# A change to a kernel

A Trainium2 kernel in Tile for eight cores. Each change is traced through the code before it is run; then its result is given, and at the end why.

## The inputs

From the reference program:

~~~python
kernel_name = 'mk_adaln_d1_jaxref_r8_604416'
~~~

The reference program's inputs, by name, type and shape, before any split over the cores:

~~~text
L0_attn_x: bfloat16 [32, 256, 128]
L0_attn_w_qkv: bfloat16 [384, 128]
L0_attn_b_qkv: bfloat16 [384]
L0_attn_w1_write: bfloat16 [64, 128]
L0_attn_w2_write: bfloat16 [64, 128]
L0_attn_w1_read: bfloat16 [64, 128]
L0_attn_w2_read: bfloat16 [64, 128]
L0_attn_w_out: bfloat16 [128, 128]
L0_attn_b_out: bfloat16 [128]
L0_attn_decay_logits: bfloat16 [16]
L0_attn_bias_scale: bfloat16 [16]
L0_ffn_Wg: bfloat16 [128, 8]
L0_ffn_W1: bfloat16 [8, 128, 256]
L0_ffn_W2: bfloat16 [8, 128, 256]
L0_ffn_W3: bfloat16 [8, 256, 128]
L0_c: bfloat16 [32, 128]
L0_wmod: bfloat16 [128, 768]
~~~

## The kernel

This version passes the check below.

~~~python
from concourse import mybir
import concourse.bass as bass
A = mybir.AluOpType
AF = mybir.ActivationFunctionType
AX = mybir.AxisListType
F = mybir.dt.float32
BF = mybir.dt.bfloat16
HF = mybir.dt.float16
SH = ("core_a", "core_b", "hbm")
def input_shard_spec():
    return {"L0_attn_x": (SH, None, None), "L0_c": (SH, None)}
def bcast(ap, axis, n):
    ap = ap.unsqueeze(axis)
    shape = list(ap.shape)
    shape[axis] = n
    return ap.to_broadcast(shape)
def kernel(tc, ins, outs):
    nc = tc.nc
    V, S, G, T = nc.vector, nc.scalar, nc.gpsimd, nc.tensor
    NB = 4
    x_d = ins["L0_attn_x"]
    out_v = outs[0].rearrange("(r b) (p n) d -> b p r (n d)", r=8, n=2)
    from contextlib import ExitStack
    with ExitStack() as es:
        cp = es.enter_context(tc.sbuf_pool(name="const", bufs=1))
        wk = es.enter_context(tc.sbuf_pool(name="work", bufs=2))
        big = es.enter_context(tc.sbuf_pool(name="big", bufs=3))
        dr = es.enter_context(tc.tile_pool(name="dram", bufs=1, space=bass.MemoryType.DRAM))
        ET = mybir.EngineType
        ms = es.enter_context(ExitStack())
        ms.enter_context(tc.manual_schedule(engines={ET.PE, ET.Activation, ET.DVE, ET.Pool, ET.SP}))
        x = cp.tile([128, NB, 2, 128], BF, name="x")
        def load_x(eng, b0, b1):
            eng.dma_start(out=x[:, b0:b1].rearrange("p b n d -> p b (n d)"), in_=x_d[b0:b1].rearrange("b (p n) d -> p b (n d)", n=2))
        c_sb = cp.tile([4, 128], BF, name="c_sb")
        wmod = cp.tile([128, 768], BF, name="wmod")
        wraw = cp.tile([128, 5, 128], BF, name="wraw")
        load_x(nc.sync, 0, 1)
        S.dma_start(out=c_sb[:], in_=ins["L0_c"][:, :])
        S.dma_start(out=wmod[:], in_=ins["L0_wmod"][:, :])
        S.preload_act_table_set("natural_log_exp_and_others")
        G.dma_start(out=wraw[:, 0:3, :], in_=ins["L0_attn_w_qkv"].rearrange("(s p) d -> p s d", p=128))
        for i, nm in enumerate(["w1_read", "w2_read", "w1_write", "w2_write"]):
            nc.sync.dma_start(out=wraw[64 * (i % 2):64 * (i % 2) + 64, 3 + i // 2, :], in_=ins["L0_attn_" + nm][:, :])
        bq = cp.tile([128, 384], BF, name="bq")
        V.memset(bq[:], 0.0)
        nc.sync.dma_start(out=bq[0:1, :], in_=ins["L0_attn_b_qkv"][:].unsqueeze(0))
        dl = cp.tile([128, 2, 16], BF, name="dl")
        nc.sync.dma_start(out=dl[:, 0, :], in_=ins["L0_attn_decay_logits"][:].partition_broadcast(128))
        nc.sync.dma_start(out=dl[:, 1, :], in_=ins["L0_attn_bias_scale"][:].partition_broadcast(128))
        load_x(nc.sync, 1, 4)
        woT = cp.tile([128, 128], BF, name="woT")
        nc.sync.dma_start_transpose(woT[:].unsqueeze(1), ins["L0_attn_w_out"][:, :])
        bout = cp.tile([1, 128], BF, name="bout")
        wg = cp.tile([128, 8], BF, name="wg")
        w1 = cp.tile([128, 8, 256], BF, name="w1")
        w2 = cp.tile([128, 8, 256], BF, name="w2")
        w3 = cp.tile([128, 8, 2, 128], BF, name="w3")
        gbo = cp.tile([128, NB, 128], HF, name="gbo")
        tieb = cp.tile([128, 8], F, name="tieb")
        mhalf = cp.tile([128, 2], F, name="mhalf")
        euler = cp.tile([128, 2], F, name="euler")
        nc.sync.dma_start(out=bout[:], in_=ins["L0_attn_b_out"][:].unsqueeze(0))
        nc.sync.dma_start(out=wg[:], in_=ins["L0_ffn_Wg"][:, :])
        nc.sync.dma_start(out=w3[:].rearrange("p e k d -> p (e k) d"), in_=ins["L0_ffn_W3"].rearrange("e (k p) d -> p (e k) d", p=128))
        ident = cp.tile([128, 128], BF, name="ident")
        G.memset(ident[:].bitcast(F), 0.0)
        G.affine_select(ident[:], ident[:], pattern=[[1, 128]], compare_op=A.not_equal, fill=1.0, base=0, channel_multiplier=-1)
        epst = cp.tile([128, 1], F, name="epst")
        V.memset(epst[:], 1e-5)
        onesb = cp.tile([128, 1], BF, name="onesb")
        V.memset(onesb[:], 1.0)
        row0 = cp.tile([128, 128], HF, name="row0")
        V.memset(row0[:], 0.0)
        V.memset(row0[0:1, :], 1.0)
        hT = [cp.tile([128, 257], HF, name=f"hT{b}") for b in range(NB)]
        for b in range(NB):
            V.memset(hT[b][:, 0:1], 0.0)
        identh = cp.tile([128, 128], HF, name="identh")
        K2 = [cp.tile([128, 8, 128], BF, name=f"K2_{i}") for i in range(2)]
        x1 = [cp.tile([128, 2, 128], F, name=f"x1_{b}") for b in range(NB)]
        h2T = [cp.tile([128, 256], HF, name=f"h2T{b}") for b in range(NB)]
        hw = [cp.tile([128, 8, 256], BF, name=f"hw{b}") for b in range(NB)]
        ys = [cp.tile([128, 256], BF, name=f"ys{b}") for b in range(NB)]
        ev = [cp.tile([128, 8, 256], BF, name=f"ev{b}") for b in range(NB)]
        WB = [cp.tile([128, 8, 256], BF, name=f"wb{i}") for i in range(2)]
        gab = cp.tile([128, NB, 2, 128], F, name="gab")
        wo = cp.tile([128, NB, 128], HF, name="wo")
        mod = cp.tile([128, 6, 4], F, name="mod")
        wqkvT = cp.tile([128, 384], BF, name="wqkvT")
        wl = cp.tile([128, 2, 2, 6, 16], BF, name="wl")
        fac = cp.tile([128, 2, 2, 16], F, name="fac")
        wmf = cp.tile([128, 2, 128], F, name="wmf")
        scT = cp.tile([128, 4], F, name="scT")
        scb = cp.tile([128, 4], BF, name="scb")
        rcs = cp.tile([128, NB + 1, 32], F, name="rcs")
        oki = cp.tile([1, 1], mybir.dt.int32, name="oki")
        with tc.psum_pool(name="psU", bufs=1) as pu, tc.psum_pool(name="psA", bufs=1) as ps:
            def mt(shape, dt, name, tag="p"):
                return ps.tile(shape, dt, name=name, tag=tag, bufs={"p": 2, "z": 1}[tag])
            def stats(src, mv, n):
                st = wk.tile([128, n, 6], F, name="st", bufs=3)
                for i in range(n):
                    V.bn_stats(st[:, i, :], src[:, i, :])
                for i in range(n):
                    V.bn_aggr(mv[:, i, :], st[:, i, :])
            xn = [cp.tile([128, 2, 128], HF, name=f"xn{b}") for b in range(NB)]
            mv1 = cp.tile([128, NB, 2, 2], F, name="mv1")
            rs1 = cp.tile([128, NB, 2], F, name="rs1")
            nm1 = cp.tile([128, NB, 2], F, name="nm1")
            def norm1(b0, b1, E):
                for b in range(b0, b1):
                    stats(x[:, b], mv1[:, b], 2)
                rs, nm = rs1[:, b0:b1].rearrange("p b n -> p (b n)"), nm1[:, b0:b1].rearrange("p b n -> p (b n)")
                mv = mv1[:, b0:b1].rearrange("p b n s -> p (b n) s")
                if b0:
                    yield
                S.activation(rs, mv[:, :, 1], AF.Ln, bias=epst[:])
                S.activation(rs, rs, AF.Exp, scale=-0.5)
                yield
                V.scalar_tensor_tensor(nm, mv[:, :, 0], -1.0, rs, op0=A.mult, op1=A.mult)
                for b in range(b0, b1):
                    for n in range(2):
                        E.tensor_scalar(xn[b][:, n, :], x[:, b, n, :], rs1[:, b, n:n + 1], nm1[:, b, n:n + 1], op0=A.mult, op1=A.add)
                yield
            ctp = mt([128, 4], BF, "ctp")
            T.transpose(ctp[:], c_sb[:], ident[0:4, 0:4])
            ce = cp.tile([128, 4], F, name="ce")
            S.activation(ce[:], ctp[:], AF.Exp, scale=-1.0)
            n0 = norm1(0, 1, V)
            next(n0)
            V.tensor_scalar_add(ce[:], ce[:], 1.0)
            V.reciprocal(ce[:], ce[:])
            V.tensor_tensor(scb[:], ctp[:], ce[:], op=A.mult)
            V.tensor_tensor(scT[:], ctp[:], ce[:], op=A.mult)
            next(n0)
            mp = mt([128, 6, 4], F, "mp", "z")
            for j in (0, 1, 3, 4):
                T.matmul(mp[:, j, :], lhsT=wmod[:, j * 128:(j + 1) * 128], rhs=scb[:], start=True, stop=True)
            tl = mt([128, 2, 128], BF, "tl")
            for i in range(2):
                T.transpose(tl[:, i, :], wraw[:, 3 + i, :], ident[:])
            mpv = mp[:].rearrange("p (a j) b -> p a j b", a=2)
            mov = mod[:].rearrange("p (a j) b -> p a j b", a=2)
            V.tensor_copy(mov[:, :, 0, :], mpv[:, :, 0, :])
            V.tensor_scalar_add(mov[:, :, 1, :], mpv[:, :, 1, :], 1.0)
            for rw in range(2):
                src = tl[:, rw, :].rearrange("p (w h c) -> p w c h", w=2, c=4)
                for w in range(2):
                    (S.copy if rw else V.tensor_copy)(wl[:, rw, w, 0:4, :], src[:, w])
                    (S.copy if rw else V.tensor_copy)(wl[:, rw, w, 4:6, :], src[:, w, 1:3, :])
            def w_qkv():
                tp = mt([128, 3, 128], BF, "tp", "z")
                for i in range(3):
                    T.transpose(tp[:, i, :], wraw[:, i, :], ident[:])
                S.mul(wqkvT[:, 0:128], tp[:, 0, :], 8 ** -0.5)
                S.copy(wqkvT[:, 128:384], tp[:, 1:3, :].rearrange("p a b -> p (a b)"))
            qtok = [cp.tile([128, 2, 2112], BF, name=f"qtok{i}") for i in range(2)]
            ktok = [cp.tile([128, 2, 8, 128], BF, name=f"ktok{i}") for i in range(2)]
            vtok = [cp.tile([128, 2, 16, 9], HF, name=f"vtok{b}") for b in range(NB)]
            msk = cp.tile([128, 2, 64], BF, name="msk")
            pos = cp.tile([128, 2], F, name="pos")
            G.iota(pos[:], pattern=[[128, 2]], base=-128, channel_multiplier=1, allow_small_or_imprecise_dtypes=True)
            def zero_tok(i):
                for kb in range(2):
                    G.memset(qtok[i][:, kb, 0:2048].rearrange("p (h x) -> p h x", x=128)[:, :, 0:64].bitcast(F), 0.0)
                    G.memset(ktok[i][:, kb, :, 0:64].bitcast(F), 0.0)
            def mask_tok(i, E, kbs=(0, 1)):
                cpy = S.copy if E is S else E.tensor_copy
                for kb in kbs:
                    cpy(qtok[i][:, kb, 0:2048].rearrange("p (h x) -> p h x", x=128)[:, :, 64:128], bcast(msk[:, 0], 1, 16))
                    cpy(ktok[i][:, kb, :, 64:128], bcast(msk[:, 1], 1, 8))
            G.memset(msk[:], 0.0)
            G.memset(msk[:, 1, 0:31], 1.0)
            G.affine_select(msk[:, 0, 0:31], msk[:, 0, 0:31], pattern=[[-4, 31]], compare_op=A.is_ge, fill=-1e36, base=-4, channel_multiplier=1)
            G.affine_select(msk[:, 1, 0:31], msk[:, 1, 0:31], pattern=[[-4, 31]], compare_op=A.is_ge, fill=0.0, base=-4, channel_multiplier=1)
            for j in range(4):
                G.affine_select(msk[:, 0, 31:63], msk[:, 0, 31:63], pattern=[[-4, 32]], compare_op=A.not_equal, fill=2.0 ** (-34 * (j - 2)), base=-j, channel_multiplier=1)
                G.affine_select(msk[:, 1, 31:63], msk[:, 1, 31:63], pattern=[[-4, 32]], compare_op=A.not_equal, fill=-2.0 ** (17 + 34 * (j - 2)), base=-j, channel_multiplier=1)
            zero_tok(0)
            for b in range(NB):
                G.memset(vtok[b][:, :, :, 8:9], 1.0)
            for i in range(2):
                G.memset(K2[i][64:128].rearrange("p i x -> p (i x)").bitcast(F), 0.0)
            lnd = cp.tile([128, 16], F, name="lnd")
            lnc = cp.tile([128, 16], F, name="lnc")
            arg = cp.tile([128, 2, 2, 16], F, name="arg")
            def decay():
                V.tensor_scalar_max(lnd[:], dl[:, 0, :], -40.0)
                S.activation(lnd[:], lnd[:], AF.Exp, scale=-1.0)
                S.activation(lnd[:], lnd[:], AF.Ln, bias=1.0)
                yield
                V.tensor_scalar_min(lnc[:], lnd[:], 0.51)
                yield
                for kb in range(2):
                    G.tensor_scalar(arg[:, kb, 0, :], lnc[:], pos[:, kb:kb + 1], -1.0, op0=A.mult, op1=A.mult)
                    G.tensor_scalar(arg[:, kb, 1, :], lnc[:], pos[:, kb:kb + 1], 1.0, op0=A.mult, op1=A.mult)
                S.activation(fac[:], arg[:], AF.Exp)
                yield
                V.tensor_tensor(fac[:, :, 0, :], fac[:, :, 0, :], bcast(dl[:, 1, :], 1, 2), op=A.mult)
                yield
            def guard_decay():
                G.tensor_scalar(rcs[:, NB, 0:16], lnd[:], 1e20 / 0.51, 1e-20, op0=A.mult, op1=A.add)
                G.tensor_copy(rcs[:, NB, 16:32], rcs[:, NB, 0:16])
            def late_setup():
                V.tensor_copy(identh[:], ident[:])
                G.memset(mhalf[:], -0.5)
                G.memset(euler[:], 2.718281828459045)
                G.iota(tieb[:], pattern=[[1, 8]], base=0, channel_multiplier=0, allow_small_or_imprecise_dtypes=True)
                G.tensor_scalar(tieb[:], tieb[:], -1e-6, 0.0, op0=A.mult, op1=A.add)
                G.memset(gbo[:].bitcast(F), 0.0)
                S.copy(wmf[:], wmod[:].rearrange("p (a j d) -> p a j d", a=2, j=3)[:, :, 2])
                yield
                gp = mt([4, 2, 128], F, "gp", "z")
                for i in range(2):
                    T.matmul(gp[:, i, :], lhsT=scT[:], rhs=wmf[:, i], start=True, stop=True)
                yield
                gm = cp.tile([4, 2, 128], F, name="gm")
                gs = cp.tile([4, 2, 128], F, name="gs")
                gv = cp.tile([4, 2, 128], F, name="gv")
                V.tensor_scalar(gs[:], gp[:], 0.0, 2.0, op0=A.is_ge, op1=A.mult)
                S.copy(gv[:], gp[:])
                V.scalar_tensor_tensor(gm[:], gv[:], -1.0, gv[:], op0=A.mult, op1=A.max)
                V.tensor_scalar_max(gm[:], gm[:], 0.25)
                V.scalar_tensor_tensor(gm[:], gs[:], -1.0, gm[:], op0=A.add, op1=A.mult)
                yield
                gd = dr.tile([4, 256], F, name="gd")
                G.dma_start(out=gd[:], in_=gm[:].rearrange("b a d -> b (a d)"))
                yield
                G.dma_start(out=gab[:].rearrange("p b a d -> p (b a d)"), in_=gd[:].rearrange("b x -> (b x)").partition_broadcast(128))
                for _ in range(3):
                    yield
                G.tensor_tensor(gbo[0:1], gab[0:1, :, 0, :], bcast(bout[:], 1, NB), op=A.mult)
                V.tensor_tensor(wo[:], gab[:, :, 0, :], bcast(woT[:], 1, NB), op=A.mult)
                yield
            res = {}
            def q_(v, o):
                return v[..., o:o + 8]
            def proj(b, kb, P, qkv, tag):
                cur = hT[b][:, 1 + 128 * kb:129 + 128 * kb]
                prv = hT[b][:, 128 * kb:128 + 128 * kb]
                pb = mt([128, 2, 6, 2, 16], F, "pb", tag)
                pbv = pb[:].rearrange("p w c r h -> p (w c) r h")
                T.matmul(pbv[:, :, 0, :], lhsT=cur, rhs=wl[:, 0].rearrange("p w c h -> p (w c h)"), start=True, stop=True)
                T.matmul(pbv[:, 6:12, 1, :], lhsT=cur, rhs=wl[:, 1, 1].rearrange("p c h -> p (c h)"), start=True, stop=True)
                T.matmul(pbv[:, 0:6, 1, :], lhsT=prv, rhs=wl[:, 1, 0].rearrange("p c h -> p (c h)"), start=True, stop=True)
                S.copy(P[:].rearrange("p w c k r h -> p (w c) k (r h)")[:, :, kb, :], pbv.rearrange("p w r h -> p w (r h)"))
                pa = mt([128, 384], F, "pa", tag)
                T.matmul(pa[:], lhsT=cur, rhs=wqkvT[:], start=True, stop=False)
                T.matmul(pa[:], lhsT=row0[:], rhs=bq[:], start=False, stop=True)
                if kb == 0:
                    V.tensor_copy(qkv[:, kb, :], pa[:])
                else:
                    S.copy(qkv[:, kb, :], pa[:])
            def phase_p(b):
                E = V
                xp = mt([128, 256], F, "xp")
                xpv = xp[:].rearrange("p (q n) -> p n q", n=2)
                for n in range(2):
                    T.matmul(xpv[:, n, :], lhsT=xn[b][:, n, :], rhs=ident[:], start=True, stop=True)
                if b == 0:
                    w_qkv()
                yield
                V.tensor_scalar(hT[b][:, 1:257], xp[:], mod[:, 1, b:b + 1], mod[:, 0, b:b + 1], op0=A.mult, op1=A.add)
                if b == 0:
                    V.tensor_scalar_mul(bq[0:1, 0:128], bq[0:1, 0:128], 8 ** -0.5)
                yield
                q, k, v = qtok[b % 2], ktok[b % 2], vtok[b]
                P = wk.tile([128, 2, 6, 2, 2, 16], BF, name="P")
                qkv = wk.tile([128, 2, 384], F, name="qkv")
                qv = q[:].rearrange("p k (w y) -> p k w y", w=2)[:, :, :, 0:1024].rearrange("p k w (i x) -> p k w i x", x=128)
                kv = k[:, :, :, 0:64].rearrange("p k i (w x) -> p k w i x", w=2)
                q5 = qkv[:, :, 0:128].rearrange("p k (w i e) -> p k w i e", w=2, e=8)
                k5 = qkv[:, :, 128:256].rearrange("p k (w i e) -> p k w i e", w=2, e=8)
                def split(kb, what="hl"):
                    cpy = S.copy if b == 0 and kb == 1 else G.tensor_copy
                    if "h" in what:
                        for w in range(2):
                            cpy(qv[:, kb, w, :, 0:16].rearrange("p i (r e) -> p i r e", r=2), bcast(q5[:, kb, w], 2, 2))
                            cpy(kv[:, kb, w].rearrange("p i (r e) -> p i r e", r=4)[:, :, 0:3:2, :], bcast(k5[:, kb, w], 2, 2))
                    if "l" not in what:
                        return
                    G.tensor_tensor(q_(qv[:, kb], 16), q5[:, kb], q_(qv[:, kb], 0), op=A.subtract)
                    G.tensor_tensor(q_(kv[:, kb], 8), k5[:, kb], q_(kv[:, kb], 0), op=A.subtract)
                for kb in range(2):
                    proj(b, kb, P, qkv, "p")
                    yield
                p1 = P[:, 0].rearrange("p c k r h -> p c (k r h)")
                p2 = P[:, 1].rearrange("p c k r h -> p c (k r h)")
                L = wk.tile([128, 6, 64], BF, name="L")
                Y = wk.tile([128, 6, 64], BF, name="Y")
                split(0)
                V.tensor_tensor(Y[:, 0:3], p1[:, 1:4], bcast(p2[:, 0], 1, 3), op=A.mult)
                V.tensor_tensor(Y[:, 3:6], p1[:, 3:6], p2[:, 2:5], op=A.mult)
                V.tensor_tensor(L[:, 0:3], bcast(p1[:, 0], 1, 3), p2[:, 1:4], op=A.mult)
                V.tensor_tensor(L[:, 3:6], p1[:, 2:5], p2[:, 3:6], op=A.mult)
                if b < 2:
                    yield
                V.tensor_tensor(L[:], L[:], Y[:], op=A.subtract)
                V.tensor_tensor(Y[:], L[:], L[:], op=A.mult)
                split(1, "hl" if b else "h")
                if b < 2:
                    yield
                if b == 0:
                    split(1, "l")
                ss = wk.tile([128, 64], F, name="ss")
                V.tensor_reduce(ss[:], Y[:].rearrange("p c m -> p m c"), axis=AX.X, op=A.add)
                V.tensor_scalar_max(ss[:], ss[:], 1e-24)
                yield
                S.activation(ss[:], ss[:], AF.Ln)
                S.activation(ss[:], ss[:], AF.Exp, scale=-0.5)
                qk = wk.tile([128, 2, 16, 8], F, name="qk")
                qf = qkv[:, :, 0:128].rearrange("p k (h e) -> p k h e", e=8)
                kf = qkv[:, :, 128:256].rearrange("p k (h e) -> p k h e", e=8)
                V.tensor_tensor(qk[:], qf, kf, op=A.mult)
                yield
                g = wk.tile([128, 2, 2, 16], F, name="g")
                V.tensor_tensor(g[:].rearrange("p k r h -> p (k r h)"), ss[:], fac[:].rearrange("p k r h -> p (k r h)"), op=A.mult)
                Lv = L[:].rearrange("p c (k r w i) -> p k r w i c", k=2, r=2, w=2)
                gv_ = g[:].rearrange("p k r (w i) -> p k r w i", w=2)
                Q = wk.tile([128, 2, 16, 128], BF, name="Q", bufs=3)
                K = wk.tile([128, 2, 8, 128], BF, name="K", bufs=3)
                vd = wk.tile([128, 32, 9], BF, name="vd")
                res[b] = (Q, K, vd)
                for kb in range(2):
                    V.tensor_tensor(kv[:, kb, :, :, 24:27], Lv[:, kb, 1, :, :, 3:6], bcast(gv_[:, kb, 1], 3, 3), op=A.mult)
                    V.tensor_tensor(kv[:, kb, :, :, 27:30], Lv[:, kb, 1, :, :, 0:3], bcast(gv_[:, kb, 1], 3, 3), op=A.mult)
                    V.tensor_tensor(qv[:, kb, :, :, 24:30], Lv[:, kb, 0], bcast(gv_[:, kb, 0], 3, 6), op=A.mult)
                nc.sync.dma_start_transpose(K[:, 0], k[:, 0].rearrange("p i x -> p (i x)"))
                nc.sync.dma_start_transpose(Q[:, 0, 0:8], q[:, 0, 0:1024])
                nc.sync.dma_start_transpose(Q[:, 0, 8:16], q[:, 0, 1024:2048])
                nc.sync.dma_start_transpose(Q[:, 1], q[:, 1, 0:2048])
                nc.sync.dma_start_transpose(K[:, 1], k[:, 1].rearrange("p i x -> p (i x)"))
                yield
                pd = wk.tile([128, 32], F, name="pd")
                V.tensor_reduce(pd[:], qk[:].rearrange("p k h e -> p (k h) e"), axis=AX.X, op=A.add)
                V.tensor_scalar(pd[:], pd[:], -80.0, 80.0, op0=A.max, op1=A.min)
                V.tensor_copy(v[:, :, :, 0:8], qkv[:, :, 256:384].rearrange("p k (h e) -> p k h e", e=8))
                yield
                S.activation(pd[:], pd[:], AF.Exp)
                yield
                G.tensor_tensor(vd[:], v[:].rearrange("p k h e -> p (k h) e"), bcast(pd[:], 2, 9), op=A.mult)
                yield
                V.tensor_copy(K2[b % 2][0:64], K[0:64, 0])
                yield
            TY = ((0, 0), (0, 1), (1, 1))
            su, pt = {}, {}
            def a_su(s):
                b, ty, h0 = s // 6, s % 6 // 2, 8 * (s % 2)
                Q, K, vd = res[b]
                kb, qb = TY[ty]
                ks = K2[b % 2] if ty == 1 else K[:, kb]
                u = su[s] = pu.tile([128, 8, 128], F, name="su", offset=4096 * (s % 2))
                for m in range(8):
                    T.matmul(u[:, m, :], lhsT=ks[:, m, :], rhs=Q[:, qb, h0 + m, :], start=m % 4 == 0, stop=m % 4 == 3, skip_group_check=True)
            def a_exp(s):
                p = pt[s] = big.tile([128, 8, 128], BF, name="pt", bufs=4)
                S.activation(p[:].rearrange("p m q -> p (m q)"), su.pop(s)[:].rearrange("p m q -> p (m q)"), AF.Exp)
            def a_pv(s):
                b, ty, h0 = s // 6, s % 6 // 2, 8 * (s % 2)
                kb, qb = TY[ty]
                if s % 6 == 0:
                    vd = res[b][2]
                    op = res[b, "op"] = ps.tile([128, 2, 16, 9], F, name="op", tag="op", bufs=1)
                    T.matmul(op[:].rearrange("p k h e -> p (k h e)"), lhsT=ident[:], rhs=vd[:].rearrange("p m e -> p (m e)"), start=True, stop=False, skip_group_check=True)
                op, p = res[b, "op"], pt.pop(s)
                for m in range(8):
                    T.matmul(op[:, qb, h0 + m, :], lhsT=p[:, m, :], rhs=vtok[b][:, kb, h0 + m, :], start=False, stop=s % 6 == 5 and m == 7, skip_group_check=True)
            def phase_z(b):
                op = res[b, "op"]
                om = op[:].rearrange("p k h e -> p (k h) e")
                rc = rcs[:, b]
                V.reciprocal(rc, om[:, :, 8])
                o = wk.tile([128, 2, 128], HF, name="o")
                V.tensor_tensor(o[:].rearrange("p k (h e) -> p (k h) e", e=8), om[:, :, 0:8], bcast(rc, 2, 8), op=A.mult)
                yield
                to = mt([128, 2, 128], HF, "to", "z")
                for kb in range(2):
                    T.transpose(to[:, kb, :], o[:, kb, :], identh[:])
                oT = wk.tile([128, 256], HF, name="oT")
                V.tensor_copy(oT[:], to[:].rearrange("p k t -> p (k t)"))
                yield
                wp = mt([128, 2, 128], F, "wp", "z")
                for n in range(2):
                    T.matmul(wp[:, n, :], lhsT=row0[:], rhs=gbo[:, b, :], start=True, stop=False)
                    T.matmul(wp[:, n, :], lhsT=oT[:].rearrange("p (q n) -> p n q", n=2)[:, n, :], rhs=wo[:, b, :], start=False, stop=True)
                V.tensor_tensor(x1[b][:], wp[:], x[:, b], op=A.add)
                mv = wk.tile([128, 2, 2], F, name="mv")
                rs = wk.tile([128, 2], F, name="rs")
                nm = wk.tile([128, 2], F, name="nm")
                stats(x1[b], mv, 2)
                yield
                if b < NB - 1:
                    S.activation(rs[:], mv[:, :, 1], AF.Ln, bias=epst[:])
                    S.activation(rs[:], rs[:], AF.Exp, scale=-0.5)
                else:
                    G.tensor_scalar(rs[:], mv[:, :, 1], 1.0, 1e-5, op0=A.mult, op1=A.add)
                    G.tensor_tensor(rs[:], rs[:], mhalf[:], op=A.pow)
                V.scalar_tensor_tensor(nm[:], mv[:, :, 0], -1.0, rs[:], op0=A.mult, op1=A.mult)
                xn2 = wk.tile([128, 2, 128], HF, name="xn2")
                for n in range(2):
                    V.tensor_scalar(xn2[:, n, :], x1[b][:, n, :], rs[:, n:n + 1], nm[:, n:n + 1], op0=A.mult, op1=A.add)
                yield
                th = mt([128, 2, 128], HF, "th", "z")
                for n in range(2):
                    T.transpose(th[:, n, :], xn2[:, n, :], identh[:])
                V.tensor_scalar(h2T[b][:], th[:].rearrange("p n t -> p (n t)"), mod[:, 4, b:b + 1], mod[:, 3, b:b + 1], op0=A.mult, op1=A.add)
                yield
                lp = mt([128, 2, 8], F, "lp", "z")
                for n in range(2):
                    T.matmul(lp[:, n, :], lhsT=h2T[b][:, 128 * n:128 * n + 128], rhs=wg[:], start=True, stop=True)
                lg = wk.tile([128, 2, 8], F, name="lg")
                V.tensor_tensor(lg[:], lp[:], bcast(tieb[:], 1, 2), op=A.add)
                mx = wk.tile([128, 2, 8], F, name="mx")
                for n in range(2):
                    V.max(mx[:, n, :], lg[:, n, :])
                ed = wk.tile([128, 2], F, name="ed")
                V.tensor_tensor(ed[:], mx[:, :, 1], mx[:, :, 0], op=A.subtract)
                yield
                if b < NB - 1:
                    S.activation(ed[:], ed[:], AF.Exp)
                else:
                    G.tensor_tensor(ed[:], euler[:], ed[:], op=A.pow)
                k1 = wk.tile([128, 2, 8], F, name="k1")
                k2 = wk.tile([128, 2, 8], F, name="k2")
                V.tensor_tensor(k2[:], lg[:], mx[:, :, 1:2].to_broadcast([128, 2, 8]), op=A.is_ge)
                V.tensor_tensor(k1[:], lg[:], mx[:, :, 0:1].to_broadcast([128, 2, 8]), op=A.is_ge)
                wt = wk.tile([128, 3, 2], F, name="wt")
                V.tensor_scalar_add(wt[:, 0], ed[:], 1.0)
                V.reciprocal(wt[:, 0], wt[:, 0])
                V.tensor_tensor(wt[:, 1], ed[:], wt[:, 0], op=A.mult)
                V.tensor_tensor(wt[:, 2], wt[:, 0], wt[:, 1], op=A.subtract)
                cw = wk.tile([128, 2, 8], BF, name="cw")
                V.tensor_tensor(k2[:], k2[:], bcast(wt[:, 1], 2, 8), op=A.mult)
                V.tensor_tensor(k1[:], k1[:], bcast(wt[:, 2], 2, 8), op=A.mult)
                V.tensor_tensor(cw[:], k1[:], k2[:], op=A.add)
                yield
                tcw = mt([8, 2, 128], BF, "tcw", "z")
                for n in range(2):
                    T.transpose(tcw[:, n, :], cw[:, n, :], ident[:])
                cwT = wk.tile([8, 256], BF, name="cwT")
                V.tensor_copy(cwT[:], tcw[:].rearrange("p n t -> p (n t)"))
                cd = dr.tile([8, 256], BF, name=f"cd{b}")
                nc.sync.dma_start(out=cd[:], in_=cwT[:])
                for _ in range(3):
                    yield
                wb = WB[b % 2]
                nc.sync.dma_start(out=wb[:].rearrange("p e t -> p (e t)"), in_=cd[:].rearrange("e t -> (e t)").partition_broadcast(128))
                res[b, "wb"] = wb
                if b < NB - 1:
                    for _ in range(4):
                        yield
                    scale_h(b)
                    yield
            def scale_h(b):
                G.tensor_tensor(hw[b][:], res[b, "wb"][:], bcast(h2T[b][:], 1, 8), op=A.mult)
            M, U = {}, {}
            H = [[cp.tile([128, 2, 256], BF, name=f"{nm}{i}") for nm in ("silu", "hh")] for i in range(3)]
            def m_uv(j):
                if j < 2:
                    U[j] = pu.tile([128, 2, 256], F, name="u", offset=4096 * j), pu.tile([128, 2, 256], F, name="v", offset=4096 * j + 2048)
                uv(j, *U[j % 2])
            def uv(j, u, v):
                b, e = j // 8, j % 8
                for m in range(2):
                    T.matmul(u[:, m, :], lhsT=w1[:, e, 128 * m:128 * m + 128], rhs=h2T[b][:], start=True, stop=True)
                for m in range(2):
                    T.matmul(v[:, m, :], lhsT=w2[:, e, 128 * m:128 * m + 128], rhs=hw[b][:, e, :], start=True, stop=True)
            def m_act(j):
                act(*U[j % 2], *H[j % 3])
            def act(u, v, sl, hh):
                S.activation(sl[:], u[:], AF.Silu)
                V.tensor_tensor(hh[:], sl[:], v[:], op=A.mult)
            def m_y(j):
                b, e = j // 8, j % 8
                if j == 0:
                    M["y", b] = mt([128, 2, 128], F, "yp")
                mm_y(j, M["y", b % 2], H[j % 3][1])
            def mm_y(j, yp, hh):
                e = j % 8
                for m in range(2):
                    for n in range(2):
                        T.matmul(yp[:, n, :], lhsT=hh[:, m, 128 * n:128 * n + 128], rhs=w3[:, e, m, :], start=(e == 0 and n == 0 and m == 0), stop=(e == 7 and m == 1), skip_group_check=True)
            def m_out(b):
                yt = wk.tile([128, 2, 128], F, name="yt")
                V.tensor_tensor(yt[:], M["y", b % 2][:], bcast(gab[:, b, 1, :], 1, 2), op=A.mult)
                (V if b == NB - 1 else G).tensor_tensor(ys[b][:].rearrange("p (n d) -> p n d", n=2), yt[:], x1[b][:], op=A.add)
            def m_slot(j, last):
                if j + 1 <= last:
                    m_uv(j + 1)
                if j >= 1:
                    m_y(j - 1)
                if j <= last:
                    m_act(j)
                if j % 8 == 0 and j:
                    m_out(j // 8 - 1)
            def fallback():
                with tc.sbuf_pool(name="fb", bufs=1) as fp:
                    dm = fp.tile([128, 256], F, name="dm")
                    past = fp.tile([128, 256], F, name="past")
                    neg = fp.tile([128, 256], F, name="neg")
                    G.iota(dm[:], pattern=[[-1, 256]], base=128, channel_multiplier=1, allow_small_or_imprecise_dtypes=True)
                    V.tensor_scalar(past[:], dm[:], 0.0, None, op0=A.is_gt)
                    V.tensor_scalar(neg[:], dm[:], 0.0, -1e30, op0=A.is_lt, op1=A.mult)
                    V.tensor_scalar_max(dm[:], dm[:], 0.0)
                    lf = fp.tile([128, 16], F, name="lf")
                    la = fp.tile([128, 16], F, name="la")
                    V.tensor_scalar_mul(lf[:], dl[:, 0, :], -1.0)
                    V.tensor_tensor(la[:], lf[:], dl[:, 0, :], op=A.max)
                    S.activation(la[:], la[:], AF.Exp, scale=-1.0)
                    S.activation(la[:], la[:], AF.Ln, bias=1.0)
                    V.scalar_tensor_tensor(lf[:], lf[:], 0.0, la[:], op0=A.max, op1=A.add)
                    zr = fp.tile([128, 288], BF, name="zr")
                    G.memset(zr[:], 0.0)
                    for i in range(2):
                        G.memset(qtok[i][:], 0.0)
                    G.memset(ktok[0][:], 0.0)
                    k = ktok[0]
                    qs, ql = [t_[:].rearrange("p k (w y) -> p k w y", w=2)[:, :, :, 0:1024].rearrange("p k w (i x) -> p k w i x", x=128) for t_ in qtok]
                    kv = k[:, :, :, 0:64].rearrange("p k i (w x) -> p k w i x", w=2)
                    for b in range(NB):
                        fb_attn(b, fp, dm, past, neg, lf, zr, qs, ql, kv)
                        for _ in phase_z(b):
                            pass
                    scale_h(NB - 1)
                    for j in range(8):
                        uv(j, *U[1])
                        act(*U[1], *H[j % 3])
                        if j < 7:
                            mm_y(j, M["y", 0], H[j % 3][1])
                    uv(8, *U[0])
            def fb_attn(b, fp, dm, past, neg, lf, zr, qs, ql, kv):
                P = wk.tile([128, 2, 6, 2, 2, 16], BF, name="P")
                qkv = wk.tile([128, 2, 384], F, name="qkv")
                q5 = qkv[:, :, 0:128].rearrange("p k (w i e) -> p k w i e", w=2, e=8)
                k5 = qkv[:, :, 128:256].rearrange("p k (w i e) -> p k w i e", w=2, e=8)
                for kb in range(2):
                    proj(b, kb, P, qkv, "z")
                    for r in range(2):
                        V.tensor_copy(q_(qs[:, kb], 8 * r), q5[:, kb])
                        V.tensor_copy(q_(kv[:, kb], 16 * r), k5[:, kb])
                    V.tensor_tensor(q_(qs[:, kb], 16), q5[:, kb], q_(qs[:, kb], 0), op=A.subtract)
                    V.tensor_tensor(q_(kv[:, kb], 8), k5[:, kb], q_(kv[:, kb], 0), op=A.subtract)
                p1 = P[:, 0].rearrange("p c k r h -> p c (k r h)")
                p2 = P[:, 1].rearrange("p c k r h -> p c (k r h)")
                L = wk.tile([128, 6, 64], BF, name="L")
                Y = wk.tile([128, 6, 64], BF, name="Y")
                V.tensor_tensor(Y[:, 0:3], p1[:, 1:4], bcast(p2[:, 0], 1, 3), op=A.mult)
                V.tensor_tensor(Y[:, 3:6], p1[:, 3:6], p2[:, 2:5], op=A.mult)
                V.tensor_tensor(L[:, 0:3], bcast(p1[:, 0], 1, 3), p2[:, 1:4], op=A.mult)
                V.tensor_tensor(L[:, 3:6], p1[:, 2:5], p2[:, 3:6], op=A.mult)
                V.tensor_tensor(L[:], L[:], Y[:], op=A.subtract)
                V.tensor_tensor(Y[:], L[:], L[:], op=A.mult)
                ss = wk.tile([128, 64], F, name="ss")
                V.tensor_reduce(ss[:], Y[:].rearrange("p c m -> p m c"), axis=AX.X, op=A.add)
                V.tensor_scalar_max(ss[:], ss[:], 1e-24)
                S.activation(ss[:], ss[:], AF.Ln)
                S.activation(ss[:], ss[:], AF.Exp, scale=-0.5)
                g4 = ss[:].rearrange("p (k r h) -> p k r h", k=2, r=2)
                V.tensor_tensor(g4[:, :, 0, :], g4[:, :, 0, :], bcast(dl[:, 1, :], 1, 2), op=A.mult)
                Lv = L[:].rearrange("p c (k r w i) -> p k r w i c", k=2, r=2, w=2)
                gv_ = g4.rearrange("p k r (w i) -> p k r w i", w=2)
                for kb in range(2):
                    V.tensor_tensor(kv[:, kb, :, :, 24:27], Lv[:, kb, 1, :, :, 3:6], bcast(gv_[:, kb, 1], 3, 3), op=A.mult)
                    V.tensor_tensor(kv[:, kb, :, :, 27:30], Lv[:, kb, 1, :, :, 0:3], bcast(gv_[:, kb, 1], 3, 3), op=A.mult)
                    V.tensor_tensor(ql[:, kb, :, :, 24:30], Lv[:, kb, 0], bcast(gv_[:, kb, 0], 3, 6), op=A.mult)
                QS = wk.tile([128, 2, 16, 128], BF, name="Q", bufs=3)
                QL = wk.tile([128, 2, 16, 128], BF, name="Q", bufs=3)
                K = wk.tile([128, 2, 8, 128], BF, name="K", bufs=3)
                for kb in range(2):
                    for dst, t_, w in ((K, ktok[0][:, kb].rearrange("p i x -> p (i x)"), 0), (QS, qtok[0][:, kb], 0), (QS, qtok[0][:, kb], 1), (QL, qtok[1][:, kb], 0), (QL, qtok[1][:, kb], 1)):
                        tz = mt([128, 8, 128], BF, "tz", "z")
                        for i in range(8):
                            T.transpose(tz[:, i, :], t_[:, 1024 * w + 128 * i:1024 * w + 128 * i + 128], ident[:])
                        V.tensor_copy(dst[:, kb, 8 * w:8 * w + 8, :], tz[:])
                op = res[b, "op"] = ps.tile([128, 2, 16, 9], F, name="op", tag="op", bufs=1)
                T.matmul(op[:].rearrange("p k h e -> p (k h e)"), lhsT=ident[:], rhs=zr[:], start=True, stop=False, skip_group_check=True)
                for qb in range(2):
                    j0 = 128 - 128 * qb
                    for h0 in range(0, 16, 2):
                        sd, si = U[1]
                        for m in range(2):
                            for kb in range(qb + 1):
                                j = j0 + 128 * kb
                                T.matmul(sd[:, m, j:j + 128], lhsT=QS[:, qb, h0 + m, :], rhs=K[:, kb, (h0 + m) % 8, :], start=True, stop=True)
                                T.matmul(si[:, m, j:j + 128], lhsT=QL[:, qb, h0 + m, :], rhs=K[:, kb, (h0 + m) % 8, :], start=True, stop=True)
                        W = fp.tile([128, 2, 256], F, name="W")
                        lt = fp.tile([128, 2, 256], F, name="lt")
                        pr = fp.tile([128, 2, 256], BF, name="pr")
                        mx = fp.tile([128, 2], F, name="mxf")
                        n = 256 - j0
                        for m in range(2):
                            V.tensor_scalar(W[:, m, j0:], dm[:, j0:], lf[:, h0 + m:h0 + m + 1], None, op0=A.mult)
                        S.activation(W[:, :, j0:], W[:, :, j0:], AF.Exp, scale=-1.0)
                        V.tensor_tensor(W[:, :, j0:], W[:, :, j0:], bcast(past[:, j0:], 1, 2), op=A.mult)
                        V.tensor_tensor(lt[:, :, j0:], W[:, :, j0:], si[:, :, j0:], op=A.mult)
                        V.tensor_tensor(lt[:, :, j0:], lt[:, :, j0:], sd[:, :, j0:], op=A.add)
                        V.tensor_tensor(lt[:, :, j0:], lt[:, :, j0:], bcast(neg[:, j0:], 1, 2), op=A.add)
                        V.tensor_reduce(mx[:], lt[:, :, j0:], axis=AX.X, op=A.max)
                        V.tensor_tensor(lt[:, :, j0:], lt[:, :, j0:], bcast(mx[:], 2, n), op=A.subtract)
                        S.activation(pr[:, :, j0:], lt[:, :, j0:], AF.Exp)
                        tz = mt([128, 2, 2, 128], BF, "tz", "z")
                        pT = fp.tile([128, 2, 2, 128], BF, name="pT")
                        for m in range(2):
                            for kb in range(qb + 1):
                                T.transpose(tz[:, m, kb, :], pr[:, m, j0 + 128 * kb:j0 + 128 * kb + 128], ident[:])
                        V.tensor_copy(pT[:, :, 0:qb + 1, :], tz[:, :, 0:qb + 1, :])
                        for m in range(2):
                            for kb in range(qb + 1):
                                T.matmul(op[:, qb, h0 + m, :], lhsT=pT[:, m, kb, :], rhs=vtok[b][:, kb, h0 + m, :], start=False, stop=qb == 1 and h0 == 14 and m == 1 and kb == 1, skip_group_check=True)
            bg = []
            def advance(g_):
                if next(g_, 0) == 0:
                    bg.remove(g_)
            def step():
                for g_ in list(bg):
                    advance(g_)
            ET = mybir.EngineType
            start = {0: [phase_p(2)], 3: [norm1(3, 4, G)], 6: [phase_z(0)], 7: [phase_p(3)], 12: [phase_z(1)], 18: [phase_z(2)], 24: [phase_z(3)]}
            p0, p1 = phase_p(0), phase_p(1)
            dec, n1, n2 = decay(), norm1(1, 2, G), norm1(2, 3, G)
            ls = late_setup()
            zero_tok(1)
            def run(*items):
                for g_ in items:
                    if isinstance(g_, tuple):
                        g_[0](*g_[1:])
                    else:
                        next(g_)
            run(p0, p0, (mask_tok, 0, V), p0, p0, dec, n1, p0, p0, n1, dec, dec, p0, n1, p0, dec, p1, p0, (mask_tok, 1, S, (0,)), p1, p0, p1, p0, p0, n2, ls,
                (mask_tok, 1, S, (1,)), p1, n2, p1, (a_su, 0), n2, p1, ls)
            pre = {0: (p0, p1, p1), 1: (p1, ls)}
            bg += [p1, ls]
            for t in range(25):
                if t < 23:
                    a_su(t + 1)
                if t >= 1:
                    a_pv(t - 1)
                if t < 24:
                    a_exp(t)
                bg[0:0] = start.get(t, [])
                if t in pre:
                    run(*pre[t])
                for g_ in list(bg):
                    if t not in pre or g_ not in (p1, ls):
                        advance(g_)
                if t == 9:
                    guard_decay()
                if t == 12:
                    nc.sync.dma_start(out=w1[:], in_=ins["L0_ffn_W1"].rearrange("e d h -> d e h"))
                    nc.sync.dma_start(out=w2[:], in_=ins["L0_ffn_W2"].rearrange("e d h -> d e h"))
            def guard_count():
                yield
                yield
                cl = wk.tile([128, NB + 1, 32], F, name="cl", bufs=1)
                okt = wk.tile([128, NB + 1, 32], BF, name="okt", bufs=1)
                V.tensor_scalar(cl[:], rcs[:], 1e-34, 1e20, op0=A.max, op1=A.min)
                V.tensor_tensor(okt[:], cl[:], rcs[:], op=A.is_equal)
                yield
                cnt = ps.tile([1, (NB + 1) * 32], F, name="cnt", tag="op", bufs=1)
                T.matmul(cnt[:], lhsT=onesb[:], rhs=okt[:].rearrange("p b h -> p (b h)"), start=True, stop=True)
                cs = wk.tile([1, 1], F, name="cs")
                V.tensor_reduce(cs[:], cnt[:], axis=AX.X, op=A.add)
                V.tensor_scalar(oki[:], cs[:], -1.0, float(128 * (NB + 1) * 32), op0=A.mult, op1=A.add)
                yield
            bg.append(guard_count())
            m_uv(0)
            M["y", 1] = mt([128, 2, 128], F, "yp")
            for j in range(8):
                m_slot(j, 8)
                step()
            while bg:
                step()
            bad = nc.values_load(oki[:], min_val=0, max_val=128 * (NB + 1) * 32)
            ms.close()
            with tc.collective(replica_groups=[list(range(8))], shared_outs=[e[:] for e in ev], sems=NB) as cc:
                def send(b):
                    cc.remote_dma_broadcast_einops(ev[b][:], ys[b][:], remote_sem=cc.sems[b], repeat="R p f -> S p R f")
                def rest(redo):
                    if redo:
                        fallback()
                    for j in range(8, 33):
                        m_slot(j, 31)
                        if j % 8 == 0:
                            send(j // 8 - 1)
                        if j == 8 and not redo:
                            scale_h(NB - 1)
                at_if = dict(M)
                with tc.If(bad != 0, preferred_fallthrough_block=False) as cmp:
                    with tc.manual_schedule(engines={ET.PE, ET.Activation, ET.DVE}):
                        rest(True)
                M.clear()
                M.update(at_if)
                with cmp.Else():
                    with tc.manual_schedule(engines={ET.PE, ET.Activation, ET.DVE}):
                        rest(False)
                for b in range(NB):
                    cc.wait_inc(cc.sems[b], 16, acquire=[ev[b][:]])
                    nc.sync.dma_start(out=out_v[b], in_=ev[b][:])
~~~

## The check

Each version is built for the chip and then run in the instruction-level simulator with its race detector on. The run must end, and the outputs must be finite and agree with the reference within bounds. A version can fail by a data race, a semaphore race, a deadlock, NaN or inf, wrong values, a read of memory that it has not written, or a refusal by the build. The simulator fills memory that was never written with NaN and refuses most reads of bytes that still belong to an earlier tile. Tile gives a tile its slot at its first write; tiles of one tag take their slots in the order in which the code first writes them, while other ready work may be reordered; a deadlock over slots is found when the kernel is built.

## Change 1, to the kernel above

~~~diff
--- before.py
+++ after.py
@@ -367,6 +367,7 @@
                 for m in range(8):
                     T.matmul(op[:, qb, h0 + m, :], lhsT=p[:, m, :], rhs=vtok[b][:, kb, h0 + m, :], start=False, stop=s % 6 == 5 and m == 7, skip_group_check=True)
             def phase_z(b):
+                f = b == NB - 1
                 op = res[b, "op"]
                 om = op[:].rearrange("p k h e -> p (k h) e")
                 rc = rcs[:, b]
@@ -377,6 +378,8 @@
                 to = mt([128, 2, 128], HF, "to", "z")
                 for kb in range(2):
                     T.transpose(to[:, kb, :], o[:, kb, :], identh[:])
+                if f:
+                    yield
                 oT = wk.tile([128, 256], HF, name="oT")
                 V.tensor_copy(oT[:], to[:].rearrange("p k t -> p (k t)"))
                 yield
@@ -384,6 +387,8 @@
                 for n in range(2):
                     T.matmul(wp[:, n, :], lhsT=row0[:], rhs=gbo[:, b, :], start=True, stop=False)
                     T.matmul(wp[:, n, :], lhsT=oT[:].rearrange("p (q n) -> p n q", n=2)[:, n, :], rhs=wo[:, b, :], start=False, stop=True)
+                if f:
+                    yield
                 V.tensor_tensor(x1[b][:], wp[:], x[:, b], op=A.add)
                 mv = wk.tile([128, 2, 2], F, name="mv")
                 rs = wk.tile([128, 2], F, name="rs")
@@ -396,6 +401,7 @@
                 else:
                     G.tensor_scalar(rs[:], mv[:, :, 1], 1.0, 1e-5, op0=A.mult, op1=A.add)
                     G.tensor_tensor(rs[:], rs[:], mhalf[:], op=A.pow)
+                    yield
                 V.scalar_tensor_tensor(nm[:], mv[:, :, 0], -1.0, rs[:], op0=A.mult, op1=A.mult)
                 xn2 = wk.tile([128, 2, 128], HF, name="xn2")
                 for n in range(2):
@@ -404,11 +410,15 @@
                 th = mt([128, 2, 128], HF, "th", "z")
                 for n in range(2):
                     T.transpose(th[:, n, :], xn2[:, n, :], identh[:])
+                if f:
+                    yield
                 V.tensor_scalar(h2T[b][:], th[:].rearrange("p n t -> p (n t)"), mod[:, 4, b:b + 1], mod[:, 3, b:b + 1], op0=A.mult, op1=A.add)
                 yield
                 lp = mt([128, 2, 8], F, "lp", "z")
                 for n in range(2):
                     T.matmul(lp[:, n, :], lhsT=h2T[b][:, 128 * n:128 * n + 128], rhs=wg[:], start=True, stop=True)
+                if f:
+                    yield
                 lg = wk.tile([128, 2, 8], F, name="lg")
                 V.tensor_tensor(lg[:], lp[:], bcast(tieb[:], 1, 2), op=A.add)
                 mx = wk.tile([128, 2, 8], F, name="mx")
@@ -421,6 +431,7 @@
                     S.activation(ed[:], ed[:], AF.Exp)
                 else:
                     G.tensor_tensor(ed[:], euler[:], ed[:], op=A.pow)
+                    yield
                 k1 = wk.tile([128, 2, 8], F, name="k1")
                 k2 = wk.tile([128, 2, 8], F, name="k2")
                 V.tensor_tensor(k2[:], lg[:], mx[:, :, 1:2].to_broadcast([128, 2, 8]), op=A.is_ge)
@@ -435,9 +446,14 @@
                 V.tensor_tensor(k1[:], k1[:], bcast(wt[:, 2], 2, 8), op=A.mult)
                 V.tensor_tensor(cw[:], k1[:], k2[:], op=A.add)
                 yield
+                if not f:
+                    yield
+                    yield
                 tcw = mt([8, 2, 128], BF, "tcw", "z")
                 for n in range(2):
                     T.transpose(tcw[:, n, :], cw[:, n, :], ident[:])
+                if f:
+                    yield
                 cwT = wk.tile([8, 256], BF, name="cwT")
                 V.tensor_copy(cwT[:], tcw[:].rearrange("p n t -> p (n t)"))
                 cd = dr.tile([8, 256], BF, name=f"cd{b}")
@@ -455,6 +471,7 @@
             def scale_h(b):
                 G.tensor_tensor(hw[b][:], res[b, "wb"][:], bcast(h2T[b][:], 1, 8), op=A.mult)
             M, U = {}, {}
+            J = 12
             H = [[cp.tile([128, 2, 256], BF, name=f"{nm}{i}") for nm in ("silu", "hh")] for i in range(3)]
             def m_uv(j):
                 if j < 2:
@@ -523,12 +540,14 @@
                         for _ in phase_z(b):
                             pass
                     scale_h(NB - 1)
-                    for j in range(8):
+                    for j in range(J):
                         uv(j, *U[1])
                         act(*U[1], *H[j % 3])
-                        if j < 7:
-                            mm_y(j, M["y", 0], H[j % 3][1])
-                    uv(8, *U[0])
+                        if j < J - 1:
+                            mm_y(j, M["y", j // 8 % 2], H[j % 3][1])
+                            if j % 8 == 7:
+                                m_out(j // 8)
+                    uv(J, *U[0])
             def fb_attn(b, fp, dm, past, neg, lf, zr, qs, ql, kv):
                 P = wk.tile([128, 2, 6, 2, 2, 16], BF, name="P")
                 qkv = wk.tile([128, 2, 384], F, name="qkv")
@@ -666,8 +685,8 @@
             bg.append(guard_count())
             m_uv(0)
             M["y", 1] = mt([128, 2, 128], F, "yp")
-            for j in range(8):
-                m_slot(j, 8)
+            for j in range(J):
+                m_slot(j, J)
                 step()
             while bg:
                 step()
@@ -679,12 +698,13 @@
                 def rest(redo):
                     if redo:
                         fallback()
-                    for j in range(8, 33):
+                    send(0)
+                    if not redo:
+                        scale_h(NB - 1)
+                    for j in range(J, 33):
                         m_slot(j, 31)
                         if j % 8 == 0:
                             send(j // 8 - 1)
-                        if j == 8 and not redo:
-                            scale_h(NB - 1)
                 at_if = dict(M)
                 with tc.If(bad != 0, preferred_fallthrough_block=False) as cmp:
                     with tc.manual_schedule(engines={ET.PE, ET.Activation, ET.DVE}):
~~~

### Trace

1. The hunks, in diff order.
 - `phase_z` gains `f = b == NB - 1`.
 - For f, a `yield` falls between the transposes into `to` (PSUM tag "z", bufs 1) and the copy to `oT`.
 - For f, a `yield` falls between the `wp` matmuls (tag "z") and `x1[b]`.
 - The else branch around `A.pow` on `rs` gains a `yield`.
 - For f, a `yield` comes after the `th` transposes and another after the `lp` matmuls (both "z").
 - The else branch after the `ed` pow gains a `yield`.
 - For not f, two yields come before `tcw` ("z"); for f, one comes after its transposes.
 - `J = 12` is added. In `fallback`, j runs to J, `mm_y` picks `M["y", j // 8 % 2]`, `m_out(0)` is added, and the tail is `uv(J, ...)`.
 - The prologue MoE loop runs 12 slots with last = 12.
 - `rest` issues `send(0)`, then `scale_h(3)` when not redo, then slots from 12.

2. Prologue MoE, j = 0..11 with `m_slot(j, 12)`. At j=0 `m_uv(1)` and `m_act(0)` are issued. At j=7 `m_uv(8)` is issued, which reads `hw[1][:, 0]` and `h2T[1]`. At j=8 come `m_uv(9)`, `m_y(7)`, `m_act(8)` and `m_out(0)`. At j=11 come `m_uv(12)`, `m_y(10)` and `m_act(11)`. The highest u/v index is 12, so b=1, e=4. `m_y(8)` writes `M["y", 1]`, which exists through `M["y", 1] = mt(...)` before the loop. The last group read by `m_out(0)` is finished, since `m_y(7)` precedes it in the same slot.

3. Is `hw[1]` written before `m_uv(8)`? In `phase_z` for b<3 the yields are: after `o` (1), `oT` (2), `stats` (3), `xn2` (4), `h2T` (5), `ed` (6), `cw` (7), the two new ones (8, 9), three after `cd` (10 to 12) and four after `wb` (13 to 16). `scale_h` therefore runs in the 17th `next`. For b=1 the first `next` is at t=12 and the 13th at t=24; the steps at j=0, 1, 2, 3 give 14 to 17. `scale_h(1)` is written after `m_slot(3)`, ahead of `m_uv(8)` in `m_slot(7)`. `hw[0]` starts at t=6 and is written at t=22. `hw[2]` starts at t=18, reaches its 17th `next` at j=9, and is read only from j=15. This closes.

4. Tag "z" has one slot: `bufs={"p": 2, "z": 1}[tag]`. Before the change every "z" tile was written and read inside one `next`. For b=3 the writer and the reader now lie in different steps. Can another generator write a "z" tile in the gap? The candidate is `phase_z(2)`, whose `tcw` has been moved by two steps.
 Order in `bg`: `bg[0:0] = start.get(t, [])` puts a new generator at the front, so z3 is advanced before z2 in each pass.
 z2 `next` counts: t=18 is 1, t=19 is 2 (`to`), t=20 is 3 (`wp`), t=21 is 4, t=22 is 5 (`th`), t=23 is 6 (`lp`), t=24 is 7 (`cw`), j=0 is 8, j=1 is 9, j=2 is 10. The 10th `next` passes the second new yield and issues `tcw`, `cwT` and the `cd` DMA.
 z3 `next` counts: t=24 is 1 (`o`), j=0 is 2 (`to` written, yield), j=1 is 3 (`oT` read, yield), j=2 is 4 (`wp` written, yield), j=3 is 5 (`x1` reads `wp`).
 Both meet at j=2.

5. Step j=2 written out.
 - z3: `T.matmul(wp[:, n, :], ...)` four times; then `if f: yield`.
 - z2: `T.transpose(tcw[:, n, :], cw[:, n, :], ident[:])`, then `V.tensor_copy(cwT[:], tcw[:]...)`.
 - Step j=3, z3: `V.tensor_tensor(x1[b][:], wp[:], x[:, b], op=A.add)`.
 The first write of `tcw` takes the one "z" slot, held by `wp` until its last accessor, the `x1` add, has run. On DVE, `cwT` is written ahead of that `x1` add, and `cwT` needs `tcw`. The chain is: `tcw` transpose waits for the `x1` add; the `x1` add stands behind the `cwT` copy on DVE; the `cwT` copy waits for the `tcw` transpose. That is a cycle.

6. Could the order be bent so the cycle opens? `ms.enter_context(tc.manual_schedule(engines={ET.PE, ET.Activation, ET.DVE, ET.Pool, ET.SP}))` covers this part and is closed only by `ms.close()` after `values_load`; by its name it holds PE and DVE to the written order. The PSUM page of the Trainium skill also gives VectorE's queue as strict FIFO, so once `cwT` is queued first, the add cannot overtake it. Could the two tiles have separate slots? Both are `mt(..., "z")` from pool `ps`, one slot. Could z2 have lagged or led by a step? The `if t not in pre or ...` skip applies only at t=0 and 1, before z2 exists; `advance` removes a generator only when `next(g_, 0)` returns 0, and yields return None. The counts of step 4 stand.

7. Are the other gaps exposed? z3's `to` gap spans the end of j=0 to j=1; z2 does only a bare yield at j=0, and at j=1 only its second bare yield, so that gap is clean. `th`, `lp` and `tcw` of z3 fall at nexts 8, 10 and 14, after z2 has used its last "z" tile. z1 passed its `tcw` at its 10th `next`, t=21, when z2 was at its 4th `next`, which uses no "z" tile. Only the `wp` gap collides.

8. Remaining places. `guard_count` uses tag "op" at its third `next`, also at j=2; `op` of b=3 was read by z3 at t=24, so it closes. In `fallback`, generators are drained one at a time, so the "z" gaps do not interleave. j = 0..10 feed `mm_y`, j=7 calls `m_out(0)`, and `uv(12, *U[0])` matches what `m_slot(12, 31)` then expects, since 12 % 2 = 0 and `H[11 % 3]` holds slot 11. In `rest`, `send(0)` follows `m_out(0)`; `send(1)` to `send(3)` come at j=16, 24, 32. `scale_h(3)` precedes `m_uv(24)`. No fault here.

9. Weighing: the MoE reshuffle is consistent. The two yields given to the b<3 generators put z2's `tcw` exactly in the step where z3 has written `wp` and not read it, with one "z" slot and DVE in written order. The cycle does not depend on timing, and a deadlock over slots is found when the kernel is built. The forecast is a deadlock, with the small doubt that the scheduler might order the `x1` add ahead of `cwT`.

Verdict before the run: it deadlocks (chance of passing: 7 in 100).

### Result

The version deadlocked.

~~~text
concourse.bass_interp.DeadlockException: Deadlock detected!
Tile tcw_1386 (needed by I-1387, InstMatmult from kernel.py::454) is waiting for a slot of tag 'z' of pool 'psA' (bufs=1); all of that tag's slots are held by wp_1381.
If the tiles on a line above must be live at the same time, raise bufs= for their tag or give some of them another tag.
Core 0, ins I-1388, InstMatmult from kernel.py::454 deadlocked waiting for instruction I-1387, InstMatmult from kernel.py::454 to start in instruction I-1388
Core 0, ins I-1390, InstTensorCopy from kernel.py::458 deadlocked waiting for instruction I-1387, InstMatmult from kernel.py::454 to complete in instruction I-1390
Core 0, ins I-1390, InstTensorCopy from kernel.py::458 deadlocked waiting for instruction I-1388, InstMatmult from kernel.py::454 to complete in instruction I-1390
Core 0, ins I-1392, InstDMACopy from kernel.py::460 deadlocked waiting for instruction I-1390, InstTensorCopy from kernel.py::458 to complete in instruction I-1392
Core 0, ins I-1395, InstTensorScalarPtr from kernel.py::676 deadlocked waiting for instruction I-1390, InstTensorCopy from kernel.py::458 to start in instruction I-1395
Core 0, ins I-1396, InstTensorTensor from kernel.py::677 deadlocked waiting for instruction I-1395, InstTensorScalarPtr from kernel.py::676 to complete in instruction I-1396
Core 0, ins I-1397, InstMatmult from kernel.py::483 deadlocked waiting for instruction I-1388, InstMatmult from kernel.py::454 to start in instruction I-1397
Core 0, ins I-1398, InstMatmult from kernel.py::483 deadlocked waiting for instruction I-1397, InstMatmult from kernel.py::483 to start in instruction I-1398
Core 0, ins I-1399, InstMatmult from kernel.py::485 deadlocked waiting for instruction I-1398, InstMatmult from kernel.py::483 to start in instruction I-1399
Core 0, ins I-1400, InstMatmult from kernel.py::485 deadlocked waiting for instruct
~~~

## Trying a fix

Step 5 found this fault: `tcw_1386` is z2's tile, `wp_1381` z3's, and I-1390 is the `cwT` copy standing ahead of `x1`. The second yield under `if not f:` is at fault; with one, `tcw` falls at j=1, after `oT` is written.

~~~diff
--- before.py
+++ after.py
@@ -448,5 +448,4 @@
                 yield
                 if not f:
-                    yield
                     yield
                 tcw = mt([8, 2, 128], BF, "tcw", "z")
~~~

z2 issues `tcw` in its 9th `next`, j=1. z3 comes first there and reads `to` into `oT`, so the slot is released by work already queued; `wp` at j=2 follows the `cwT` copy. Keeping no yield would hit `to` at j=0. `scale_h(1)` moves to j=2 and `scale_h(2)` to j=8, both ahead of their readers. The remaining risk is a fault in the reshuffled arms that the deadlock hid. Chance of passing: 85 in 100.

The patched version passed the check.

The run confirms that leaving one `yield` under `if not f:` clears the deadlock and that the reshuffled slots pass with it; the patched version was not run on a chip. The patch cures the fault for the check. It gives up one of the two steps by which `tcw` was put back for b<3. A third `yield` there would, by the counts, also close it, at j=3, behind the `x1` add; no run tested that.

## Why change 1 failed

`mt` gives tag "z" one slot, so under a fixed queue order the last read of a "z" tile must not stand behind work that waits for the next "z" tile. In the first passing kernel each `phase_z` tile of that tag was written and last read inside one `next`, and no other generator could come between. The `if f: yield` after the `wp` matmuls took that protection away, and the two yields under `if not f:` put z2's `tcw` and its `cwT` copy into the gap, ahead of the `x1` add on DVE.

On a chip. The build stops while the instructions are being ordered, so no program exists and nothing reaches a chip.

The trace in hindsight. The forecast was right, by the right cause. Steps 4 and 5 decided it: the `next` counts put z3's `wp` and z2's `tcw` both at j=2, and the message names exactly that holder and that waiter. Recounted, the 17th `next` of `scale_h(1)` at j=3, z2's `tcw` at its 10th and z3's `wp` at its 4th hold for the failing version.

Step 7's "Only the `wp` gap collides" holds, and the patched version bears it out: with `tcw` one step earlier no other gap stopped the run. Step 6's doubt whether the order could bend is settled by the message, as is the closing doubt that the `x1` add might go first. Step 6 read `manual_schedule` "by its name", a guess about the builder which the result bears out.

Two statements are false, though neither touches the outcome. Step 4 says that before the change every "z" tile was written and read inside one `next`; that is true of `phase_z`, but `gp` in `late_setup` is written before a `yield` and read after it, at t=1, before any `phase_z` starts. Step 8 puts the "op" tile of `guard_count` at its third `next`, at j=2; the third issues only `cl` and `okt`, and `cnt` comes in the fourth, at j=3.

To carry over. When a yield is put between the write and the last read of a tile whose tag has one slot, count the `next` calls of every other generator using that tag, and see whether one first writes its tile within the gap. If one does and the queue order is fixed, check that the last read of the held tile does not stand, directly or through another engine, behind work that waits for that write.
